# A change to a kernel

A Trainium2 kernel in Tile for eight cores. Each change is traced through the code before it is run; then its result is given, and at the end why.

## The inputs

From the reference program:

~~~python
kernel_name = 'mk_prb_d1_jaxref_r8_c0c512'
~~~

The reference program's inputs, by name, type and shape, before any split over the cores:

~~~text
L0_attn_hidden_states: bfloat16 [2, 512, 512]
L0_attn_qkv_w: bfloat16 [12288, 512]
L0_attn_out_w: bfloat16 [512, 4096]
L0_attn_gate_w: bfloat16 [4096, 512]
L0_attn_norm_w: bfloat16 [4096]
L0_ffn_W_base: bfloat16 [512, 512]
L0_ffn_b_base: bfloat16 [512]
L0_ffn_W_router: bfloat16 [8, 512]
L0_ffn_A: bfloat16 [8, 16, 512]
L0_ffn_B: bfloat16 [8, 512, 16]
~~~

## The kernel

This version passes the check below.

~~~python
import ml_dtypes
import numpy as np
from contextlib import ExitStack
import concourse.bass as bass
from concourse import mybir
F32 = mybir.dt.float32
BF16 = mybir.dt.bfloat16
AF = mybir.ActivationFunctionType
ALU = mybir.AluOpType
GROUPS = [list(range(8))]
ALL = ("core_a", "core_b", "hbm")
PIECES = [
    (0, (0, 1, 2, 3), 0, 512),
    (1, (0,), 0, 512),
    (1, (1,), 0, 512),
    (1, (2,), 0, 512),
    (1, (3,), 0, 256),
    (1, (3,), 256, 512),
]
ZP = [(0, (0, 1, 2, 3)), (1, (0, 1))]
def input_shard_spec():
    return {
        "L0_attn_qkv_w": (ALL, None),
        "L0_attn_gate_w": (ALL, None),
        "L0_attn_out_w": (None, ALL),
        "L0_attn_norm_w": (ALL,),
    }
def _slopes():
    h = np.arange(32, dtype=np.float64) + 1.0
    base = 1.0 / 2.0 ** (8.0 / 32)
    factor = 1.0 - 1 / (31 + 1e-05) + 1e-05
    return (base**h) * factor
def _decay_table():
    d = np.arange(256)[None, :] - np.arange(128)[:, None]
    e = np.exp(-_slopes()[None, :, None] * np.maximum(d, 0)[:, None, :]) * (d >= 0)[:, None, :]
    e = np.concatenate([e, e[:, :, 0:128]], axis=2)
    e = e.reshape(128, 8, 4, 384).transpose(1, 0, 2, 3)
    return np.ascontiguousarray(e).astype(ml_dtypes.bfloat16)
def _chunk_table():
    sl = _slopes().reshape(8, 1, 4, 1)
    qd = np.exp(-sl * (np.arange(256) + 1.0))
    qd = np.broadcast_to(qd, (8, 128, 4, 256)).reshape(8, 128, 1024)
    m = 128 * np.arange(2)[None, None, :, None] + np.arange(128)[None, :, None, None]
    kd = np.exp(-sl.reshape(8, 1, 1, 4) * (255.0 - m)).reshape(8, 128, 8)
    return np.concatenate([qd, kd], axis=2).astype(ml_dtypes.bfloat16)
def kernel(tc, ins, outs):
    nc = tc.nc
    x = ins["L0_attn_hidden_states"]
    qkv_w, gate_w = ins["L0_attn_qkv_w"], ins["L0_attn_gate_w"]
    out_w, norm_w = ins["L0_attn_out_w"], ins["L0_attn_norm_w"]
    W_base, b_base = ins["L0_ffn_W_base"], ins["L0_ffn_b_base"]
    W_router, A, B = ins["L0_ffn_W_router"], ins["L0_ffn_A"], ins["L0_ffn_B"]
    out = outs[0]
    decay_dram = nc.inline_tensor(_decay_table(), name="decay")
    chunk_dram = nc.inline_tensor(_chunk_table(), name="chunk")
    rp = np.arange(128) % 16
    sel_np = np.zeros((128, 4, 128), ml_dtypes.bfloat16)
    for j in range(4):
        sel_np[np.arange(128), j, 64 + 16 * j + rp] = 1.0
    selx_np = np.zeros((128, 4, 128), ml_dtypes.bfloat16)
    for c in range(4):
        selx_np[np.arange(128), c, 16 * c + rp] = 1.0
        selx_np[np.arange(128), c, 64 + 16 * c + rp] = 1.0
    sel_np = np.concatenate([sel_np[:, 0:2], selx_np], axis=1)
    sel_dram = nc.inline_tensor(sel_np.reshape(128, 768), name="selmat")
    with ExitStack() as ctx:
        cst = ctx.enter_context(tc.tile_pool(name="cst", bufs=1))
        wk = ctx.enter_context(tc.tile_pool(name="wk", bufs=2))
        ps = ctx.enter_context(
            tc.tile_pool(name="ps", bufs=2, space=bass.MemoryType.PSUM)
        )
        ctx.enter_context(tc.manual_schedule())
        BUFS = {"proj": 3, "sc": 2, "at": 2, "misc": 1}
        def psum(shape, dt, tag, name):
            return ps.tile(shape, dt, name=name, tag=tag, bufs=BUFS[tag])
        xt = [cst.tile([128, 512], BF16, name=f"xt{i}") for i in range(4)]
        xt2 = [cst.tile([128, 2, 512], BF16, name=f"xu{i}") for i in range(2)]
        W = cst.tile([128, 4, 4, 384], BF16, name="W")
        gT = cst.tile([128, 4, 512], BF16, name="gT")
        owT = cst.tile([128, 4, 512], BF16, name="owT")
        wbT = cst.tile([128, 4, 512], BF16, name="wbT")
        AT = cst.tile([128, 4, 144], BF16, name="AT")
        T = cst.tile([128, 4, 384], BF16, name="T")
        QK = cst.tile([128, 1032], BF16, name="QK")
        nc.sync.dma_start(out=xt[0][:], in_=x[0, 0:128, :])
        tiny = cst.tile([128, 1], F32, name="tiny")
        warm = cst.tile([128, 512], BF16, name="warm")
        nc.vector.memset(tiny[:], 0.0)
        nc.vector.memset(warm[:], 1.0)
        for j in range(1, 4):
            nc.scalar.dma_start(out=xt[j][:], in_=x[0, 128 * j : 128 * j + 128, :])
        nc.scalar.activation(tiny[:], tiny[:], AF.Silu)
        pid = nc.sync.partition_id()
        for h in range(4):
            nc.sync.dma_start_transpose(W[:, :, h], qkv_w[384 * h : 384 * h + 384, :])
        xo = cst.tile([128, 512], BF16, name="xo")
        sel = cst.tile([128, 6, 128], BF16, name="sel")
        nw = cst.tile([128, 4], BF16, name="nw")
        bb = cst.tile([128, 512], BF16, name="bb")
        wr = cst.tile([16, 512], BF16, name="wr")
        bn = cst.tile([128, 4, 8, 16], BF16, name="bn")
        BT = cst.tile([128, 4, 128], BF16, name="BT")
        def own_loads():
            for b in range(2):
                nc.sync.dma_start(
                    out=xo[64 * b : 64 * b + 64, :],
                    in_=x[b].rearrange("(j s p) c -> s j p c", j=4, s=8)[
                        bass.ds(pid, 1)
                    ].rearrange("s j p c -> (s j) p c"),
                )
        def mid_loads():
            for i in range(2):
                nc.sync.dma_start(
                    out=xt2[i][:],
                    in_=x[1, 256 * i : 256 * i + 256, :].rearrange("(t p) c -> p t c", p=128),
                )
            nc.sync.dma_start(
                out=T[:],
                in_=decay_dram[bass.ds(pid, 1)].rearrange("o p h c -> (o p) h c"),
            )
            own_loads()
            with nc.allow_non_contiguous_dma(reason="small"):
                nc.sync.dma_start(out=nw[:], in_=norm_w[:].rearrange("(h p) -> p h", p=128))
            nc.sync.dma_start_transpose(gT[:], gate_w[:, :])
            nc.sync.dma_start_transpose(owT[:], out_w[:, :])
            nc.sync.dma_start(
                out=QK[:], in_=chunk_dram[bass.ds(pid, 1)].rearrange("o p c -> (o p) c")
            )
        def bn_loads():
            with nc.allow_non_contiguous_dma(reason="small"):
                for ob in range(4):
                    nc.gpsimd.dma_start(
                        out=bn[:, ob],
                        in_=B[:, 128 * ob : 128 * ob + 128, :].rearrange("e p r -> p e r"),
                    )
        def late_loads():
            nc.gpsimd.memset(wr[:], 0.0)
            nc.gpsimd.dma_start(out=wr[0:8, :], in_=W_router[:, :])
            nc.sync.dma_start(
                out=sel[:], in_=sel_dram[:, :].rearrange("p (a m) -> p a m", a=6)
            )
            with nc.allow_non_contiguous_dma(reason="small"):
                nc.sync.dma_start(
                    out=bb[:],
                    in_=b_base[:].rearrange("(o c) -> o c", o=1).broadcast_to([128, 512]),
                )
            nc.sync.dma_start_transpose(AT[:, :, 0:128], A[:, :, :].rearrange("e r d -> (e r) d"))
            nc.sync.dma_start_transpose(AT[:, :, 128:144], wr[:])
            nc.sync.dma_start_transpose(wbT[:], W_base[:, :])
            nc.sync.dma_start_transpose(BT[:], bn[:].rearrange("p o e r -> p (o e r)"))
        ident = cst.tile([128, 128], BF16, name="ident")
        nc.gpsimd.affine_select(
            out=ident[:], in_=warm[:, 0:128], pattern=[[-1, 128]],
            compare_op=ALU.is_equal, fill=0.0, base=0, channel_multiplier=1,
        )
        mhalf = cst.tile([128, 1], F32, name="mhalf")
        nc.vector.memset(mhalf[:], -0.5)
        pwm = psum([128, 512], F32, "misc", "pwarm")
        NW = 8
        for i in range(NW):
            nc.tensor.matmul(
                pwm[:], warm[:, 0:128], warm[:], start=(i == 0), stop=(i == NW - 1)
            )
        xnT = [cst.tile([128, 4, 512], BF16, name=f"xnT{b}") for b in range(2)]
        xoT = cst.tile([128, 4, 128], BF16, name="xoT")
        def ln_stats(t):
            st = wk.tile([128, 6], F32, name="st", bufs=9)
            mv = wk.tile([128, 2], F32, name="mv", bufs=9)
            nc.vector.bn_stats(st[:], t)
            nc.vector.bn_aggr(mv[:], st[:])
            return mv
        def ln_rstd(mv):
            rs = wk.tile([128, 1], F32, name="rs", bufs=9)
            ve = wk.tile([128, 1], F32, name="ve", bufs=9)
            nc.vector.tensor_scalar(ve[:], mv[:, 1:2], 1e-5, None, op0=ALU.add)
            nc.gpsimd.tensor_tensor(rs[:], ve[:], mhalf[:], op=ALU.pow)
            return mv, rs
        def ln_norm(t, mr):
            mv, rs = mr
            xn = wk.tile([128, 512], BF16, name="xn", bufs=9)
            nc.vector.tensor_scalar(
                xn[:], t, mv[:, 0:1], rs[:], op0=ALU.subtract, op1=ALU.mult
            )
            return xn
        def transp(xn, t):
            for a in range(2):
                pt = psum([128, 2, 128], BF16, "sc", "pt")
                for k in range(2):
                    c = 128 * (2 * a + k)
                    nc.tensor.transpose(pt[:, k], xn[:, c : c + 128], ident[:])
                nc.scalar.copy(xnT[0][:, 2 * a : 2 * a + 2, t : t + 128], pt[:])
        q, v, s_ = {}, {}, {}
        tg = [cst.tile([128, 4, 512], F32, name=f"tg{b}") for b in range(2)]
        def proj_T(b, lhs, dest, func, scale):
            p = psum([128, 512], F32, "proj", "pp")
            for k in range(4):
                nc.tensor.matmul(
                    p[:], lhs(k), xnT[b][:, k], start=(k == 0), stop=(k == 3)
                )
            nc.scalar.activation(dest, p[:], func, scale=scale)
        def proj_v(b, j):
            p = psum([128, 4, 128], F32, "proj", "pv")
            for k in range(4):
                nc.tensor.matmul(
                    p[:], xnT[b][:, k, 128 * j : 128 * j + 128],
                    W[:, k, :, 256:384],
                    start=(k == 0), stop=(k == 3),
                )
            r = cst.tile([128, 4, 128], BF16, name=f"v{b}{j}")
            nc.scalar.activation(r[:], p[:], AF.Silu)
            v[b, j] = r
        KT = {
            (b, i): cst.tile([128, 2, 2, 256], BF16, name=f"K{b}{i}")
            for b in range(2) for i in range(2)
        }
        def kk(b, h, t):
            return KT[b, h // 2][:, t // 256, h % 2, t % 256 : t % 256 + 128]
        def silu_qk(b, h, o, p):
            if o == 0:
                q[b, h] = cst.tile([128, 512], BF16, name=f"q{b}{h}")
                nc.scalar.activation(q[b, h][:], p[:], AF.Silu)
            else:
                nc.scalar.activation(
                    KT[b, h // 2][:, :, h % 2], p[:].rearrange("p (a c) -> p a c", a=2), AF.Silu
                )
        def half_mm(p, h, o, t, w):
            for k in range(4):
                nc.tensor.matmul(
                    p, W[:, k, h, o : o + 128], xnT[0][:, k, t : t + w],
                    start=(k == 0), stop=(k == 3),
                )
        def half_out(p, h, o, c):
            if o == 0:
                if c == 0:
                    q[0, h] = cst.tile([128, 512], BF16, name=f"q0{h}")
                nc.scalar.activation(q[0, h][:, 256 * c : 256 * c + 256], p[:], AF.Silu)
            else:
                nc.scalar.activation(KT[0, h // 2][:, c, h % 2], p[:], AF.Silu)
        def proj_half(h, o, c):
            p = psum([128, 256], F32, "proj", "ph")
            half_mm(p[:], h, o, 256 * c, 256)
            half_out(p, h, o, c)
        def v_head(p, j, h):
            for k in range(4):
                nc.tensor.matmul(
                    p[:, h], xnT[0][:, k, 128 * j : 128 * j + 128], W[:, k, h, 256:384],
                    start=(k == 0), stop=(k == 3),
                )
        def proj_qk(b, h, o):
            p = psum([128, 512], F32, "proj", "pp")
            for k in range(4):
                nc.tensor.matmul(
                    p[:], W[:, k, h, o : o + 128], xnT[b][:, k], start=(k == 0), stop=(k == 3)
                )
            silu_qk(b, h, o, p)
        def proj_q(b, h):
            proj_qk(b, h, 0)
            q_dec(b, h)
        def proj_k(b, h):
            proj_qk(b, h, 128)
        def proj_g(b, h):
            proj_T(
                b, lambda k: gT[:, k, 128 * h : 128 * h + 128], tg[b][:, h], AF.Tanh, 0.5
            )
        def score(b, h, *chunks):
            for c in chunks:
                p = psum([128, 384], F32, "sc", "psc")
                t = 256 * c
                nc.tensor.matmul(
                    p[:, 0:256], kk(b, h, t), q[b, h][:, t : t + 256],
                    start=True, stop=True,
                )
                nc.tensor.matmul(
                    p[:, 256:384], kk(b, h, t + 128),
                    q[b, h][:, t + 128 : t + 256], start=True, stop=True,
                )
                s = wk.tile([128, 384], BF16, name=f"s{c}", tag=f"s{c}", bufs=8)
                nc.vector.tensor_tensor(s[:], p[:], T[:, h], op=ALU.mult)
                s_[b, c, h] = s
        kt, vd, qd, KV = {}, {}, {}, {}
        def k_tok(b, i):
            kt[b, i] = cst.tile([128, 4, 128], BF16, name=f"kt{b}{i}")
            nc.sync.dma_start_transpose(
                kt[b, i][:], KT[b, i][:, 0].rearrange("p h c -> p (h c)")
            )
        def q_dec(b, h):
            qd[b, h] = cst.tile([128, 256], BF16, name=f"qd{b}{h}")
            nc.gpsimd.tensor_tensor(
                qd[b, h][:], q[b, h][:, 256:512], QK[:, 256 * h : 256 * h + 256], op=ALU.mult
            )
        def v_dec(b, j):
            vd[b, j] = cst.tile([128, 4, 128], BF16, name=f"vd{b}{j}")
            nc.gpsimd.tensor_tensor(
                vd[b, j][:], v[b, j][:],
                QK[:, 1024 + 4 * j : 1028 + 4 * j]
                .rearrange("p (h o) -> p h o", o=1)
                .broadcast_to([128, 4, 128]),
                op=ALU.mult,
            )
        def state(b):
            p = psum([128, 4, 128], F32, "proj", "pkv")
            for h in range(4):
                for j in range(2):
                    nc.tensor.matmul(
                        p[:, h], kt[b, h // 2][:, 2 * (h % 2) + j], vd[b, j][:, h], start=(j == 0), stop=(j == 1)
                    )
            KV[b] = cst.tile([128, 4, 128], BF16, name=f"KV{b}")
            nc.scalar.copy(KV[b][:], p[:])
        y, sq, pa_ = {}, {}, {}
        def av(b, i, tag="at", hs=(0, 1, 2, 3)):
            n = len(hs)
            pa = psum([128, n, 128], F32, tag, "pa")
            for h in hs:
                c = i // 2
                ops = [(v[b, 2 * c][:, h], s_[b, c, h][:, 128 * (i % 2) : 128 * (i % 2) + 128])]
                if i % 2:
                    ops.append((v[b, i][:, h], s_[b, c, h][:, 256:384]))
                if c:
                    r = 128 * (i % 2)
                    ops.append((KV[b][:, h], qd[b, h][:, r : r + 128]))
                for m, (lt, rh) in enumerate(ops):
                    nc.tensor.matmul(
                        pa[:, h - hs[0]], lt, rh, start=(m == 0), stop=(m == len(ops) - 1)
                    )
            if hs[0] == 0:
                y[b, i] = wk.tile([128, 4, 128], BF16, name="y", bufs=4)
                sq[b, i] = wk.tile([128, 4, 128], BF16, name="sq", bufs=4)
            hr = slice(hs[0], hs[0] + n)
            nc.vector.scalar_tensor_tensor(
                y[b, i][:, hr], tg[b][:, hr, 128 * i : 128 * i + 128], 1.0, pa[:],
                op0=ALU.add, op1=ALU.mult,
            )
            pa_[b, i, hs[0]] = pa, hr
        pq_ = {}
        def square(b, i, h0=0):
            pa, hr = pa_[b, i, h0]
            nc.scalar.activation(sq[b, i][:, hr], pa[:], AF.Square)
        sa = {}
        def sumh(b, i):
            hf = wk.tile([128, 2, 128], BF16, name="hf", bufs=4)
            nc.vector.tensor_tensor(hf[:], sq[b, i][:, 0:2], sq[b, i][:, 2:4], op=ALU.add)
            sa[b, i] = hf
        def ssq(b, i):
            if i == 0:
                pq_[b] = psum([128, 4], F32, "misc", "pq")
            src = sa.get((b, i))
            n = 4 if src is None else 2
            if src is None:
                src = sq[b, i]
            for h in range(n):
                nc.tensor.matmul(
                    pq_[b][:, i : i + 1], src[:, h], warm[:, 0:1],
                    start=(h == 0), stop=(h == n - 1),
                )
        ow2 = cst.tile([128, 4, 512], BF16, name="ow2")
        nwf = cst.tile([128, 4], F32, name="nwf")
        def prep_ow():
            nc.vector.tensor_scalar(nwf[:], nw[:], 32.0, None, op0=ALU.mult)
            for h in range(4):
                nc.vector.tensor_scalar(
                    ow2[:, h], owT[:, h], nwf[:, h : h + 1], None, op0=ALU.mult
                )
        NE = range(len(PIECES))
        SH = [[128, len(js), hi - lo] for _, js, lo, hi in PIECES]
        po = [cst.tile(SH[e], BF16, name=f"po{e}") for e in NE]
        rc = [cst.tile(SH[e], BF16, name=f"rc{e}") if e else None for e in NE]
        rd = cst.tile([64, 512], BF16, name="rd")
        ev = [cst.tile(SH[e], BF16, name=f"ev{e}") for e in NE]
        zs = [cst.tile([128, len(js)], F32, name=f"zs{z}") for z, (_, js) in enumerate(ZP)]
        zrows = [slice(64 * b + 16 * js[0], 64 * b + 16 * js[-1] + 16) for b, js in ZP]
        zrt = [cst.tile([128, 8], F32, name=f"zr{z}") for z in range(len(ZP))]
        zr = [zrt[z][zrows[z], :] for z in range(len(ZP))]
        def outproj(b, j, c0=0, c1=512, tag="proj", eng="act"):
            for e, (pb, js, lo, hi) in enumerate(PIECES):
                if pb == b and j in js and lo <= c0 and c1 <= hi:
                    break
            p = psum([128, c1 - c0], F32, tag, "po")
            for h in range(4):
                nc.tensor.matmul(
                    p[:], y[b, j][:, h], ow2[:, h, c0:c1], start=(h == 0), stop=(h == 3)
                )
            dst = po[e][:, js.index(j), c0 - lo : c1 - lo]
            if eng == "act":
                nc.scalar.copy(dst, p[:])
            else:
                nc.vector.tensor_copy(dst, p[:])
        base = cst.tile([128, 512], F32, name="base")
        F = {}
        def ffn_b():
            ph = psum([128, 136], F32, "proj", "phl")
            for k in range(4):
                nc.tensor.matmul(ph[:], xoT[:, k], AT[:, k, 0:136], start=(k == 0), stop=(k == 3))
            lg = wk.tile([128, 8], F32, name="lg")
            hh = wk.tile([128, 128], F32, name="hh")
            nc.vector.tensor_copy(lg[:], ph[:, 128:136])
            nc.vector.tensor_copy(hh[:], ph[:, 0:128])
            mx = wk.tile([128, 8], F32, name="mx")
            ix = wk.tile([128, 8], mybir.dt.uint32, name="ix")
            nc.vector.max(out=mx[:], in_=lg[:])
            nc.vector.max_index(out=ix[:], in_max=mx[:], in_values=lg[:])
            ixf = wk.tile([128, 2], F32, name="ixf")
            nc.vector.tensor_copy(ixf[:], ix[:, 0:2])
            df = wk.tile([128, 1], F32, name="df")
            nc.vector.tensor_tensor(df[:], mx[:, 0:1], mx[:, 1:2], op=ALU.subtract)
            th = wk.tile([128, 1], F32, name="th")
            nc.scalar.activation(th[:], df[:], AF.Tanh, scale=0.5)
            io8 = wk.tile([128, 8], F32, name="io8")
            nc.gpsimd.iota(
                io8[:], pattern=[[1, 8]], base=0, channel_multiplier=0,
                allow_small_or_imprecise_dtypes=True,
            )
            xb = wk.tile([128, 512], F32, name="xb")
            nc.gpsimd.tensor_tensor(xb[:], xo[:], bb[:], op=ALU.add)
            F.update(th=th, io8=io8, xb=xb, hh=hh, ixf=ixf)
        def ffn_c():
            w12 = wk.tile([128, 2], F32, name="w12")
            nc.vector.tensor_scalar(w12[:, 0:1], F["th"][:], 1.0, None, op0=ALU.add)
            nc.vector.tensor_scalar(
                w12[:, 1:2], F["th"][:], -1.0, 1.0, op0=ALU.mult, op1=ALU.add
            )
            cb = wk.tile([128, 2, 8], F32, name="cb")
            for i in range(2):
                nc.vector.tensor_scalar(
                    cb[:, i], F["io8"][:], F["ixf"][:, i : i + 1], w12[:, i : i + 1],
                    op0=ALU.is_equal, op1=ALU.mult,
                )
            cmb = wk.tile([128, 8], F32, name="cmb")
            nc.vector.tensor_tensor(cmb[:], cb[:, 0], cb[:, 1], op=ALU.add)
            hw = wk.tile([128, 8, 16], BF16, name="hw")
            nc.vector.tensor_tensor(
                hw[:], F["hh"][:].rearrange("p (e r) -> p e r", e=8),
                cmb[:].rearrange("p (e o) -> p e o", o=1).broadcast_to([128, 8, 16]),
                op=ALU.mult,
            )
            F["hw"] = hw
        def ffn_d():
            pw = psum([128, 128], BF16, "proj", "pw")
            nc.tensor.transpose(pw[:], F["hw"][:].rearrange("p e r -> p (e r)"), ident[:])
            hwT = wk.tile([128, 128], BF16, name="hwT")
            nc.vector.tensor_copy(hwT[:], pw[:])
            pf = psum([128, 512], F32, "proj", "pf")
            for k in range(4):
                nc.tensor.matmul(pf[:], xoT[:, k], wbT[:, k], start=(k == 0), stop=False)
            nc.tensor.matmul(pf[:], hwT[:], BT[:].rearrange("p o c -> p (o c)"), start=False, stop=True)
            nc.vector.tensor_tensor(base[:], pf[:], F["xb"][:], op=ALU.add)
        rr = [cst.tile([128, 1], F32, name=f"rr{b}") for b in range(2)]
        def z_send(z):
            b, js = ZP[z]
            nc.vector.tensor_scalar(
                zs[z][:], pq_[b][:, js[0] : js[-1] + 1], 4096 * 1e-5 / 8, None, op0=ALU.add
            )
            s = SEMS.pop(0)
            inc = cc.remote_dma_broadcast_einops(
                zr[z], zs[z][:], remote_sem=s,
                rearrange="R (S p) j -> S (j p) R", sizes={"p": 16},
            )
            cc.wait_inc(s, inc, acquire=[zr[z]])
        def z_finish(z):
            b, js = ZP[z]
            o = zrows[z]
            ms = wk.tile([128, 1], F32, name="ms")
            nc.vector.tensor_reduce(
                ms[o, :], zr[z], axis=mybir.AxisListType.X, op=ALU.add
            )
            nc.gpsimd.tensor_tensor(rr[b][o, :], ms[o, :], mhalf[o, :], op=ALU.pow)
        zx = cst.tile([128, 2, 4], F32, name="zx")
        zxr = cst.tile([128, 8], F32, name="zxr")
        rrx = cst.tile([128, 1], F32, name="rrx")
        XR = {3: slice(0, 64), 4: slice(64, 128), 5: slice(64, 128)}
        bxt = [cst.tile([128, n, 128 // n], F32, name=f"bx{n}") for n in (1, 2)]
        bx = {3: bxt[0][:, 0], 4: bxt[1][:, 0], 5: bxt[1][:, 1]}
        rx = {
            e: cst.tile([128, (PIECES[e][3] - PIECES[e][2]) // 4], BF16, name=f"rx{e}")
            for e in (3, 4, 5)
        }
        def base_x(n):
            o = 64 * (n - 1)
            r = 96 + 16 * (n - 1)
            for c in range(4):
                nc.sync.dma_start(
                    out=bxt[n - 1][o + 16 * c : o + 16 * c + 16],
                    in_=base[r : r + 16, :].rearrange("p (n c f) -> p n c f", n=n, c=4)[:, :, c],
                )
        def zx_send():
            nc.vector.tensor_scalar(
                zx[:],
                pq_[1][:, 2:4].rearrange("p (j o) -> p j o", o=1).broadcast_to([128, 2, 4]),
                4096 * 1e-5 / 8, None, op0=ALU.add,
            )
            s = SEMS.pop(0)
            inc = cc.remote_dma_broadcast_einops(
                zxr[:], zx[:].rearrange("p j c -> p (j c)"), remote_sem=s,
                rearrange="R (S p) j -> S (j p) R", sizes={"p": 16},
            )
            cc.wait_inc(s, inc, acquire=[zxr[:]])
        def zx_finish():
            ms = wk.tile([128, 1], F32, name="msx")
            nc.vector.tensor_reduce(ms[:], zxr[:], axis=mybir.AxisListType.X, op=ALU.add)
            nc.gpsimd.tensor_tensor(rrx[:], ms[:], mhalf[:], op=ALU.pow)
        def reduce_x(e, tag):
            b, js, c0, c1 = PIECES[e]
            w = (c1 - c0) // 4
            pr = psum([128, w], F32, tag, "prx")
            for c in range(4):
                nc.tensor.matmul(
                    pr[:], sel[:, 2 + c], rc[e][:, 0, w * c : w * c + w],
                    start=(c == 0), stop=(c == 3),
                )
            o = XR[e]
            nc.vector.scalar_tensor_tensor(
                rx[e][o, :], pr[o, :], rrx[o, :], bx[e][o], op0=ALU.mult, op1=ALU.add
            )
        def gather_x(e, eng):
            s = SEMS.pop(0)
            dst = ev[e][:, 0].rearrange("p (c f) -> p c f", c=4)
            inc = cc.remote_dma_broadcast_einops(
                dst, rx[e][XR[e], :], remote_sem=s,
                repeat="R (c p) f -> S (R p) c f", sizes={"p": 16},
            )
            cc.wait_inc(s, inc, acquire=[dst])
            store(e, eng)
        def a2a(e):
            s = SEMS.pop(0)
            inc = cc.remote_dma_broadcast_einops(
                rc[e][:], po[e][:], remote_sem=s,
                rearrange="R (S p) j c -> S (R p) j c", sizes={"p": 16},
            )
            cc.wait_inc(s, inc, acquire=[rc[e][:]])
        res = [cst.tile([128, SH[e][2]], BF16, name=f"res{e}") for e in NE]
        def reduce(e, tag="sc"):
            b, js, c0, c1 = PIECES[e]
            pr = psum([128, c1 - c0], F32, tag, "pr")
            nc.tensor.matmul(pr[:], sel[:, js[0]], rc[e][:, 0], start=True, stop=True)
            lo = 64 * b + 32 * (js[0] // 2)
            o = slice(lo, lo + 32)
            nc.vector.scalar_tensor_tensor(
                res[e][o, :], pr[o, :], rr[b][o, 0:1], base[o, c0:c1],
                op0=ALU.mult, op1=ALU.add,
            )
        def scatter0():
            s = SEMS.pop(0)
            inc = cc.remote_dma_broadcast_einops(
                rd[:], po[0][:], remote_sem=s, op=ALU.add,
                reduce="R (S p) j c -> S (j p) c", sizes={"p": 16},
            )
            cc.wait_inc(s, inc, acquire=[rd[:]], acquire_for_writing=[po[0][:]])
        def reduce0():
            nc.vector.scalar_tensor_tensor(
                res[0][0:64, :], rd[:], rr[0][0:64, 0:1], base[0:64, :],
                op0=ALU.mult, op1=ALU.add,
            )
        def gather(e, eng=None):
            b, js, c0, c1 = PIECES[e]
            r0 = 64 * b + 16 * js[0]
            s = SEMS.pop(0)
            inc = cc.remote_dma_broadcast_einops(
                ev[e][:], res[e][r0 : r0 + 16 * len(js), :], remote_sem=s,
                repeat="R (j p) c -> S (R p) j c", sizes={"p": 16},
            )
            cc.wait_inc(s, inc, acquire=[ev[e][:]])
            if eng is not False:
                store(e, eng)
        def store(e, eng=None):
            b, js, c0, c1 = PIECES[e]
            (eng or nc.sync).dma_start(
                out=out[b, 128 * js[0] : 128 * js[-1] + 128, c0:c1].rearrange(
                    "(j q) c -> q j c", q=128
                ),
                in_=ev[e][:],
            )
        mv = [ln_stats(xt[0][:])]
        rs0 = ln_rstd(mv[0])
        mv.append(ln_stats(xt[1][:]))
        transp(ln_norm(xt[0][:], rs0), 0)
        rs1 = ln_rstd(mv[1])
        pv = [psum([128, 4, 128], F32, "at", "pv") for _ in range(2)]
        p0 = [psum([128, 256], F32, "proj", "ph") for _ in range(2)]
        def first(j, ks):
            t = slice(128 * j, 128 * j + 128)
            for k in ks:
                for o in (0, 128):
                    nc.tensor.matmul(
                        p0[o // 128][:, t], W[:, k, 0, o : o + 128], xnT[0][:, k, t],
                        start=(k == 0), stop=(k == 3),
                    )
                nc.tensor.matmul(
                    pv[j][:, 0], xnT[0][:, k, t], W[:, k, 0, 256:384],
                    start=(k == 0), stop=(k == 3),
                )
        first(0, (0, 1))
        transp(ln_norm(xt[1][:], rs1), 128)
        first(0, (2, 3))
        rs23 = []
        for j in (2, 3):
            mv.append(ln_stats(xt[j][:]))
            rs23.append(ln_rstd(mv[j]))
        for j in (2, 3):
            nc.sync.dma_start_transpose(
                xnT[0][:, :, 128 * j : 128 * j + 128], ln_norm(xt[j][:], rs23[j - 2])[:]
            )
        mid_loads()
        first(1, range(4))
        for o in (0, 128):
            half_out(p0[o // 128], 0, o, 0)
        for h in range(1, 4):
            proj_half(h, 0, 0)
            proj_half(h, 128, 0)
            for j in range(2):
                v_head(pv[j], j, h)
        for j in range(2):
            v[0, j] = cst.tile([128, 4, 128], BF16, name=f"v0{j}")
            nc.scalar.activation(v[0, j][:], pv[j][:], AF.Silu)
        k_tok(0, 0)
        k_tok(0, 1)
        XB = [xt2[0][:, 0], xt2[0][:, 1], xt2[1][:, 0], xt2[1][:, 1]]
        mst = [wk.tile([128, 6], F32, name="st", bufs=9) for _ in XB]
        mmv = [wk.tile([128, 2], F32, name="mv", bufs=9) for _ in XB]
        m = {}
        def b1_stage(i, a):
            if a == 0:
                nc.vector.bn_stats(mst[i][:], XB[i])
            elif a == 1:
                nc.vector.bn_aggr(mmv[i][:], mst[i][:])
            elif a == 2:
                m[i] = ln_rstd(mmv[i])
            else:
                nc.sync.dma_start_transpose(
                    xnT[1][:, :, 128 * i : 128 * i + 128], ln_norm(XB[i], m[i])[:]
                )
        for i, a in ((0, 0), (1, 0), (0, 1), (1, 1), (0, 2), (1, 2), (2, 0), (3, 0)):
            b1_stage(i, a)
        proj_half(0, 0, 1)
        proj_half(0, 128, 1)
        for i, a in ((2, 1), (0, 3), (3, 1), (1, 3), (2, 2), (3, 2)):
            b1_stage(i, a)
        for h in range(1, 3):
            proj_half(h, 0, 1)
            proj_half(h, 128, 1)
        score(0, 0, 0)
        b1_stage(2, 3)
        proj_half(3, 0, 1)
        proj_half(3, 128, 1)
        score(0, 1, 0)
        b1_stage(3, 3)
        proj_v(0, 2)
        score(0, 2, 0)
        mo = ln_rstd(ln_stats(xo[:]))
        for j in range(2):
            v_dec(0, j)
        for h in range(4):
            q_dec(0, h)
        bn_loads()
        proj_v(0, 3)
        score(0, 3, 0)
        nc.sync.dma_start_transpose(xoT[:], ln_norm(xo[:], mo)[:])
        late_loads()
        proj_g(0, 0)
        score(0, 0, 1)
        proj_g(0, 1)
        score(0, 1, 1)
        prep_ow()
        proj_g(0, 2)
        score(0, 2, 1)
        proj_g(0, 3)
        av(0, 0)
        av(0, 1)
        score(0, 3, 1)
        state(0)
        square(0, 0)
        square(0, 1)
        outproj(0, 0)
        outproj(0, 1)
        sumh(0, 0)
        sumh(0, 1)
        proj_k(1, 0)
        ssq(0, 0)
        ssq(0, 1)
        proj_k(1, 1)
        k_tok(1, 0)
        av(0, 2)
        square(0, 2)
        proj_k(1, 2)
        av(0, 3)
        square(0, 3)
        proj_k(1, 3)
        k_tok(1, 1)
        sumh(0, 2)
        outproj(0, 2)
        ssq(0, 2)
        sumh(0, 3)
        proj_q(1, 0)
        outproj(0, 3)
        ssq(0, 3)
        proj_q(1, 1)
        score(1, 0, 0)
        seen = cst.tile([1, 8], BF16, name="seen")
        for i, t in enumerate((wbT, BT, xoT, AT, owT, xnT[1], kt[0, 1], kt[1, 1])):
            nc.gpsimd.tensor_copy(seen[:, i : i + 1], t[0:1, 0, 0:1])
        with tc.collective(
            replica_groups=GROUPS, shared_outs=[rd[:], zr[0]], shared_ins=[po[0][:]], sems=2
        ) as cc:
            SEMS = list(cc.sems)
            z_send(0)
            scatter0()
            proj_q(1, 2)
            score(1, 0, 1)
            score(1, 1, 0)
            proj_q(1, 3)
            score(1, 1, 1)
            ffn_b()
            score(1, 2, 0)
            proj_v(1, 0)
            v_dec(1, 0)
            score(1, 2, 1)
            z_finish(0)
            ffn_c()
            proj_v(1, 1)
            v_dec(1, 1)
            score(1, 3, 0)
            proj_g(1, 0)
            score(1, 3, 1)
            ffn_d()
            proj_g(1, 1)
            state(1)
        with tc.collective(
            replica_groups=GROUPS,
            shared_outs=[t[:] for t in rc[1:] + ev + [zxr]] + zr[1:],
            sems=len(ZP) + 2 * len(PIECES) - 1,
        ) as cc:
            SEMS = list(cc.sems)
            reduce0()
            gather(0)
            base_x(1)
            base_x(2)
            proj_g(1, 2)
            proj_g(1, 3)
            av(1, 0)
            av(1, 1)
            square(1, 0)
            square(1, 1)
            proj_v(1, 2)
            outproj(1, 0)
            sumh(1, 0)
            ssq(1, 0)
            ssq(1, 1)
            z_send(1)
            a2a(1)
            proj_v(1, 3)
            z_finish(1)
            av(1, 2)
            square(1, 2)
            outproj(1, 1)
            a2a(2)
            reduce(1, "at")
            gather(1)
            av(1, 3, "sc", (0, 1))
            square(1, 3, 0)
            av(1, 3, "sc", (2, 3))
            square(1, 3, 2)
            outproj(1, 2, 0, 256)
            outproj(1, 2, 256, 512)
            ssq(1, 2)
            ssq(1, 3)
            zx_send()
            a2a(3)
            reduce(2, "at")
            outproj(1, 3, 0, 256)
            a2a(4)
            outproj(1, 3, 256, 512)
            zx_finish()
            a2a(5)
            gather(2, nc.scalar)
            for e in (3, 4, 5):
                reduce_x(e, "at" if e == 5 else "sc")
                gather_x(e, nc.scalar if e == 3 else nc.sync)
~~~

## The check

Each version is built for the chip and then run in the instruction-level simulator with its race detector on. The run must end, and the outputs must be finite and agree with the reference within bounds. A version can fail by a data race, a semaphore race, a deadlock, NaN or inf, wrong values, a read of memory that it has not written, or a refusal by the build. The simulator fills memory that was never written with NaN and refuses most reads of bytes that still belong to an earlier tile. Tile gives a tile its slot at its first write; tiles of one tag take their slots in the order in which the code first writes them, while other ready work may be reordered; a deadlock over slots is found when the kernel is built.

## Change 1, to the kernel above

~~~diff
--- before.py
+++ after.py
@@ -30,19 +30,17 @@
     base = 1.0 / 2.0 ** (8.0 / 32)
     factor = 1.0 - 1 / (31 + 1e-05) + 1e-05
     return (base**h) * factor
-def _decay_table():
-    d = np.arange(256)[None, :] - np.arange(128)[:, None]
-    e = np.exp(-_slopes()[None, :, None] * np.maximum(d, 0)[:, None, :]) * (d >= 0)[:, None, :]
-    e = np.concatenate([e, e[:, :, 0:128]], axis=2)
-    e = e.reshape(128, 8, 4, 384).transpose(1, 0, 2, 3)
-    return np.ascontiguousarray(e).astype(ml_dtypes.bfloat16)
-def _chunk_table():
+def _tables():
     sl = _slopes().reshape(8, 1, 4, 1)
-    qd = np.exp(-sl * (np.arange(256) + 1.0))
-    qd = np.broadcast_to(qd, (8, 128, 4, 256)).reshape(8, 128, 1024)
-    m = 128 * np.arange(2)[None, None, :, None] + np.arange(128)[None, :, None, None]
-    kd = np.exp(-sl.reshape(8, 1, 1, 4) * (255.0 - m)).reshape(8, 128, 8)
-    return np.concatenate([qd, kd], axis=2).astype(ml_dtypes.bfloat16)
+    t = np.arange(128)
+    d = (t[None, :] - t[:, None])[None, :, None, :]
+    dm = (np.exp(-sl * np.maximum(d, 0)) * (d >= 0)).reshape(8, 128, 512)
+    qd = np.broadcast_to(np.exp(-sl * (t + 1.0)), (8, 128, 4, 128)).reshape(8, 128, 512)
+    kd = np.exp(-sl[..., 0] * (127.0 - t)[None, :, None])
+    kl = np.concatenate([kd, np.broadcast_to(np.exp(-sl[..., 0] * 128.0), (8, 128, 4))], axis=2)
+    hi = kl.astype(ml_dtypes.bfloat16)
+    lo = kl - hi.astype(np.float64)
+    return np.concatenate([dm, qd, hi.astype(np.float64), lo], axis=2).astype(ml_dtypes.bfloat16)
 def kernel(tc, ins, outs):
     nc = tc.nc
     x = ins["L0_attn_hidden_states"]
@@ -51,8 +49,7 @@
     W_base, b_base = ins["L0_ffn_W_base"], ins["L0_ffn_b_base"]
     W_router, A, B = ins["L0_ffn_W_router"], ins["L0_ffn_A"], ins["L0_ffn_B"]
     out = outs[0]
-    decay_dram = nc.inline_tensor(_decay_table(), name="decay")
-    chunk_dram = nc.inline_tensor(_chunk_table(), name="chunk")
+    table_dram = nc.inline_tensor(_tables(), name="table")
     rp = np.arange(128) % 16
     sel_np = np.zeros((128, 4, 128), ml_dtypes.bfloat16)
     for j in range(4):
@@ -80,8 +77,8 @@
         owT = cst.tile([128, 4, 512], BF16, name="owT")
         wbT = cst.tile([128, 4, 512], BF16, name="wbT")
         AT = cst.tile([128, 4, 144], BF16, name="AT")
-        T = cst.tile([128, 4, 384], BF16, name="T")
-        QK = cst.tile([128, 1032], BF16, name="QK")
+        TQ = cst.tile([128, 1040], BF16, name="TQ")
+        kl = cst.tile([128, 8], F32, name="kl")
         nc.sync.dma_start(out=xt[0][:], in_=x[0, 0:128, :])
         tiny = cst.tile([128, 1], F32, name="tiny")
         warm = cst.tile([128, 512], BF16, name="warm")
@@ -115,17 +112,13 @@
                     in_=x[1, 256 * i : 256 * i + 256, :].rearrange("(t p) c -> p t c", p=128),
                 )
             nc.sync.dma_start(
-                out=T[:],
-                in_=decay_dram[bass.ds(pid, 1)].rearrange("o p h c -> (o p) h c"),
+                out=TQ[:], in_=table_dram[bass.ds(pid, 1)].rearrange("o p c -> (o p) c")
             )
             own_loads()
             with nc.allow_non_contiguous_dma(reason="small"):
                 nc.sync.dma_start(out=nw[:], in_=norm_w[:].rearrange("(h p) -> p h", p=128))
             nc.sync.dma_start_transpose(gT[:], gate_w[:, :])
             nc.sync.dma_start_transpose(owT[:], out_w[:, :])
-            nc.sync.dma_start(
-                out=QK[:], in_=chunk_dram[bass.ds(pid, 1)].rearrange("o p c -> (o p) c")
-            )
         def bn_loads():
             with nc.allow_non_contiguous_dma(reason="small"):
                 for ob in range(4):
@@ -210,18 +203,18 @@
             nc.scalar.activation(r[:], p[:], AF.Silu)
             v[b, j] = r
         KT = {
-            (b, i): cst.tile([128, 2, 2, 256], BF16, name=f"K{b}{i}")
+            (b, i): cst.tile([128, 4, 2, 128], BF16, name=f"K{b}{i}")
             for b in range(2) for i in range(2)
         }
         def kk(b, h, t):
-            return KT[b, h // 2][:, t // 256, h % 2, t % 256 : t % 256 + 128]
+            return KT[b, h // 2][:, t, h % 2]
         def silu_qk(b, h, o, p):
             if o == 0:
                 q[b, h] = cst.tile([128, 512], BF16, name=f"q{b}{h}")
                 nc.scalar.activation(q[b, h][:], p[:], AF.Silu)
             else:
                 nc.scalar.activation(
-                    KT[b, h // 2][:, :, h % 2], p[:].rearrange("p (a c) -> p a c", a=2), AF.Silu
+                    KT[b, h // 2][:, :, h % 2], p[:].rearrange("p (a c) -> p a c", a=4), AF.Silu
                 )
         def half_mm(p, h, o, t, w):
             for k in range(4):
@@ -235,7 +228,10 @@
                     q[0, h] = cst.tile([128, 512], BF16, name=f"q0{h}")
                 nc.scalar.activation(q[0, h][:, 256 * c : 256 * c + 256], p[:], AF.Silu)
             else:
-                nc.scalar.activation(KT[0, h // 2][:, c, h % 2], p[:], AF.Silu)
+                nc.scalar.activation(
+                    KT[0, h // 2][:, 2 * c : 2 * c + 2, h % 2],
+                    p[:].rearrange("p (a c) -> p a c", a=2), AF.Silu,
+                )
         def proj_half(h, o, c):
             p = psum([128, 256], F32, "proj", "ph")
             half_mm(p[:], h, o, 256 * c, 256)
@@ -262,62 +258,75 @@
             proj_T(
                 b, lambda k: gT[:, k, 128 * h : 128 * h + 128], tg[b][:, h], AF.Tanh, 0.5
             )
-        def score(b, h, *chunks):
-            for c in chunks:
-                p = psum([128, 384], F32, "sc", "psc")
-                t = 256 * c
-                nc.tensor.matmul(
-                    p[:, 0:256], kk(b, h, t), q[b, h][:, t : t + 256],
+        def score(b, h):
+            p = psum([128, 4, 128], F32, "sc", "psc")
+            for t in range(4):
+                nc.tensor.matmul(
+                    p[:, t], kk(b, h, t), q[b, h][:, 128 * t : 128 * t + 128],
                     start=True, stop=True,
                 )
-                nc.tensor.matmul(
-                    p[:, 256:384], kk(b, h, t + 128),
-                    q[b, h][:, t + 128 : t + 256], start=True, stop=True,
-                )
-                s = wk.tile([128, 384], BF16, name=f"s{c}", tag=f"s{c}", bufs=8)
-                nc.vector.tensor_tensor(s[:], p[:], T[:, h], op=ALU.mult)
-                s_[b, c, h] = s
+            s = wk.tile([128, 4, 128], BF16, name="s", bufs=8)
+            nc.vector.tensor_tensor(
+                s[:], p[:],
+                TQ[:, 128 * h : 128 * h + 128]
+                .rearrange("p (o c) -> p o c", o=1)
+                .broadcast_to([128, 4, 128]),
+                op=ALU.mult,
+            )
+            s_[b, h] = s
         kt, vd, qd, KV = {}, {}, {}, {}
         def k_tok(b, i):
-            kt[b, i] = cst.tile([128, 4, 128], BF16, name=f"kt{b}{i}")
+            kt[b, i] = cst.tile([128, 6, 128], BF16, name=f"kt{b}{i}")
             nc.sync.dma_start_transpose(
-                kt[b, i][:], KT[b, i][:, 0].rearrange("p h c -> p (h c)")
+                kt[b, i][:], KT[b, i][:, 0:3].rearrange("p t h c -> p (t h c)")
             )
         def q_dec(b, h):
-            qd[b, h] = cst.tile([128, 256], BF16, name=f"qd{b}{h}")
+            qd[b, h] = cst.tile([128, 3, 128], BF16, name=f"qd{b}{h}")
             nc.gpsimd.tensor_tensor(
-                qd[b, h][:], q[b, h][:, 256:512], QK[:, 256 * h : 256 * h + 256], op=ALU.mult
-            )
-        def v_dec(b, j):
+                qd[b, h][:],
+                q[b, h][:, 128:512].rearrange("p (t c) -> p t c", t=3),
+                TQ[:, 512 + 128 * h : 640 + 128 * h]
+                .rearrange("p (o c) -> p o c", o=1)
+                .broadcast_to([128, 3, 128]),
+                op=ALU.mult,
+            )
+        def v_dec(b, j, eng="dve"):
             vd[b, j] = cst.tile([128, 4, 128], BF16, name=f"vd{b}{j}")
-            nc.gpsimd.tensor_tensor(
-                vd[b, j][:], v[b, j][:],
-                QK[:, 1024 + 4 * j : 1028 + 4 * j]
-                .rearrange("p (h o) -> p h o", o=1)
-                .broadcast_to([128, 4, 128]),
-                op=ALU.mult,
-            )
-        def state(b):
+            if eng == "pool":
+                nc.gpsimd.tensor_tensor(
+                    vd[b, j][:], v[b, j][:],
+                    kl[:, 0:4].rearrange("p (h o) -> p h o", o=1).broadcast_to([128, 4, 128]),
+                    op=ALU.mult,
+                )
+                return
+            for h in range(4):
+                nc.vector.tensor_scalar(
+                    vd[b, j][:, h], v[b, j][:, h], kl[:, h : h + 1], None, op0=ALU.mult
+                )
+        def state(b, j):
             p = psum([128, 4, 128], F32, "proj", "pkv")
             for h in range(4):
-                for j in range(2):
-                    nc.tensor.matmul(
-                        p[:, h], kt[b, h // 2][:, 2 * (h % 2) + j], vd[b, j][:, h], start=(j == 0), stop=(j == 1)
-                    )
-            KV[b] = cst.tile([128, 4, 128], BF16, name=f"KV{b}")
-            nc.scalar.copy(KV[b][:], p[:])
+                nc.tensor.matmul(
+                    p[:, h], kt[b, h // 2][:, 2 * j + h % 2], vd[b, j][:, h],
+                    start=True, stop=True,
+                )
+            KV[b, j] = cst.tile([128, 4, 128], BF16, name=f"KV{b}{j}")
+            if j == 0:
+                nc.scalar.copy(KV[b, j][:], p[:])
+                return
+            for h in range(4):
+                nc.vector.scalar_tensor_tensor(
+                    KV[b, j][:, h], KV[b, j - 1][:, h], kl[:, 4 + h : 5 + h], p[:, h],
+                    op0=ALU.mult, op1=ALU.add,
+                )
         y, sq, pa_ = {}, {}, {}
         def av(b, i, tag="at", hs=(0, 1, 2, 3)):
             n = len(hs)
             pa = psum([128, n, 128], F32, tag, "pa")
             for h in hs:
-                c = i // 2
-                ops = [(v[b, 2 * c][:, h], s_[b, c, h][:, 128 * (i % 2) : 128 * (i % 2) + 128])]
-                if i % 2:
-                    ops.append((v[b, i][:, h], s_[b, c, h][:, 256:384]))
-                if c:
-                    r = 128 * (i % 2)
-                    ops.append((KV[b][:, h], qd[b, h][:, r : r + 128]))
+                ops = [(v[b, i][:, h], s_[b, h][:, i])]
+                if i:
+                    ops.append((KV[b, i - 1][:, h], qd[b, h][:, i - 1]))
                 for m, (lt, rh) in enumerate(ops):
                     nc.tensor.matmul(
                         pa[:, h - hs[0]], lt, rh, start=(m == 0), stop=(m == len(ops) - 1)
@@ -354,12 +363,8 @@
                 )
         ow2 = cst.tile([128, 4, 512], BF16, name="ow2")
         nwf = cst.tile([128, 4], F32, name="nwf")
-        def prep_ow():
-            nc.vector.tensor_scalar(nwf[:], nw[:], 32.0, None, op0=ALU.mult)
-            for h in range(4):
-                nc.vector.tensor_scalar(
-                    ow2[:, h], owT[:, h], nwf[:, h : h + 1], None, op0=ALU.mult
-                )
+        def prep_ow(h):
+            nc.scalar.activation(ow2[:, h], owT[:, h], AF.Copy, scale=nwf[:, h : h + 1])
         NE = range(len(PIECES))
         SH = [[128, len(js), hi - lo] for _, js, lo, hi in PIECES]
         po = [cst.tile(SH[e], BF16, name=f"po{e}") for e in NE]
@@ -633,39 +638,44 @@
         proj_half(0, 128, 1)
         for i, a in ((2, 1), (0, 3), (3, 1), (1, 3), (2, 2), (3, 2)):
             b1_stage(i, a)
-        for h in range(1, 3):
-            proj_half(h, 0, 1)
-            proj_half(h, 128, 1)
-        score(0, 0, 0)
+        nc.vector.tensor_tensor(kl[:], TQ[:, 1024:1032], TQ[:, 1032:1040], op=ALU.add)
+        for j in range(2):
+            v_dec(0, j, "pool")
+        proj_half(1, 0, 1)
+        proj_half(1, 128, 1)
+        score(0, 0)
+        proj_half(2, 0, 1)
+        proj_half(2, 128, 1)
         b1_stage(2, 3)
+        score(0, 1)
+        b1_stage(3, 3)
         proj_half(3, 0, 1)
         proj_half(3, 128, 1)
-        score(0, 1, 0)
-        b1_stage(3, 3)
         proj_v(0, 2)
-        score(0, 2, 0)
+        score(0, 2)
         mo = ln_rstd(ln_stats(xo[:]))
-        for j in range(2):
-            v_dec(0, j)
         for h in range(4):
             q_dec(0, h)
         bn_loads()
         proj_v(0, 3)
-        score(0, 3, 0)
+        score(0, 3)
+        v_dec(0, 2)
+        nc.vector.tensor_scalar(nwf[:], nw[:], 32.0, None, op0=ALU.mult)
         nc.sync.dma_start_transpose(xoT[:], ln_norm(xo[:], mo)[:])
         late_loads()
         proj_g(0, 0)
-        score(0, 0, 1)
+        prep_ow(0)
         proj_g(0, 1)
-        score(0, 1, 1)
-        prep_ow()
+        prep_ow(1)
+        state(0, 0)
         proj_g(0, 2)
-        score(0, 2, 1)
+        prep_ow(2)
+        state(0, 1)
         proj_g(0, 3)
         av(0, 0)
+        prep_ow(3)
         av(0, 1)
-        score(0, 3, 1)
-        state(0)
+        state(0, 2)
         square(0, 0)
         square(0, 1)
         outproj(0, 0)
@@ -692,7 +702,7 @@
         outproj(0, 3)
         ssq(0, 3)
         proj_q(1, 1)
-        score(1, 0, 0)
+        score(1, 0)
         seen = cst.tile([1, 8], BF16, name="seen")
         for i, t in enumerate((wbT, BT, xoT, AT, owT, xnT[1], kt[0, 1], kt[1, 1])):
             nc.gpsimd.tensor_copy(seen[:, i : i + 1], t[0:1, 0, 0:1])
@@ -703,25 +713,22 @@
             z_send(0)
             scatter0()
             proj_q(1, 2)
-            score(1, 0, 1)
-            score(1, 1, 0)
+            score(1, 1)
             proj_q(1, 3)
-            score(1, 1, 1)
             ffn_b()
-            score(1, 2, 0)
+            score(1, 2)
             proj_v(1, 0)
             v_dec(1, 0)
-            score(1, 2, 1)
             z_finish(0)
+            score(1, 3)
             ffn_c()
             proj_v(1, 1)
             v_dec(1, 1)
-            score(1, 3, 0)
             proj_g(1, 0)
-            score(1, 3, 1)
+            state(1, 0)
             ffn_d()
             proj_g(1, 1)
-            state(1)
+            state(1, 1)
         with tc.collective(
             replica_groups=GROUPS,
             shared_outs=[t[:] for t in rc[1:] + ev + [zxr]] + zr[1:],
@@ -739,6 +746,7 @@
             square(1, 0)
             square(1, 1)
             proj_v(1, 2)
+            v_dec(1, 2)
             outproj(1, 0)
             sumh(1, 0)
             ssq(1, 0)
@@ -747,6 +755,7 @@
             a2a(1)
             proj_v(1, 3)
             z_finish(1)
+            state(1, 2)
             av(1, 2)
             square(1, 2)
             outproj(1, 1)
~~~

### Trace

1. Diff, in order.
 - `_tables()` replaces two tables with one of 1040 columns: dm 512, qd 512, hi 8, lo 8.
 - `T` and `QK` become `TQ` [128,1040] plus `kl` [128,8] F32, with one load in `mid_loads`.
 - `KT` goes from [128,2,2,256] to [128,4,2,128]. `kk`, `silu_qk` and `half_out` are re-indexed.
 - `score` covers four 128-token chunks in one `psc` tile. Tags `s0`/`s1` become `s`, bufs=8.
 - `k_tok` reads `KT[b, i][:, 0:3]` into [128,6,128].
 - `q_dec` makes three chunks. `v_dec` gains a vector form. `state(b, j)` is a recurrence over j. `av` takes one diagonal term and one state term.
 - `prep_ow(h)` moves to ScalarE.
 - The call order changes from `proj_half(0, 128, 1)` on, and in both collectives.

2. Table shapes. `sl` is (8,1,4,1) and `d` is (1,128,1,128), so dm is (8,128,4,128), reshaped to 512 columns. `qd` is (8,1,4,128) broadcast to 512. `kd` is (8,1,4) times (1,128,1), giving (8,128,4); with the 128-step decay it is 8 wide. The sum is 512+512+8+8 = 1040, which equals `TQ`. `kl` adds columns 1024:1032 and 1032:1040, so hi plus lo. The shapes agree.

3. Score. For t=0, `kk(b,h,0)` is `KT[..][:, 0, h%2]`, [128,128]; for t=3 the query slice is 384:512. The tile is 4·128·4 = 2048 bytes, one bank. Each matmul writes its own columns with `start=True`. Per the Trainium skill's PSUM page, a first matmul clears bits over the bank, not data; no later matmul accumulates onto these columns, so the four results survive. `s` is written eight times in all (two b, four h) with eight slots, so no slot is waited for.

4. Writes of `KT` for b=0. Does each call fill what its readers expect? `half_out(p, h, 128, c)` writes `2 * c : 2 * c + 2`. With c=0 it writes chunks 0 and 1; with c=1, chunks 2 and 3. `p[:]` viewed with a=2 is [128,2,128], which matches.

5. Reads of `KT` for b=0 by `k_tok`. The source is `KT[b, i][:, 0:3].rearrange("p t h c -> p (t h c)")`, 3·2·128 = 768 columns: chunks 0, 1 and 2. Who writes chunk 2 before that read? Code order up to it:
 - `half_out(p0[o // 128], 0, o, 0)`: head 0, c=0, chunks 0 and 1.
 - `proj_half(h, 128, 0)` for h=1,2,3: chunks 0 and 1.
 - then `k_tok(0, 0)` and `k_tok(0, 1)`.
 - only later `proj_half(0, 128, 1)`, and heads 1, 2 and 3 with c=1.
 The previous `KT[b, i][:, 0]` was the first 256 tokens of both heads, fully written by c=0. The new range adds tokens 256–383.

6. Are the two `k_tok(0, ...)` calls moved? The hunk starting at old line 354 goes from 12 lines to 8 with new start 363, leaving an offset of 5. The next starts at 633 and becomes 638, the same offset, and its first lines are already `proj_half(0, 128, 1)`. Nothing between is altered, so the calls stand before every c=1 key projection, and the later hunks contain no second `k_tok(0, ...)`.

7. Could Tile's ordering rescue it? Dependencies follow the order in which accesses are traced. The transpose reads chunk 2 while no earlier instruction has written it; the later ACT write becomes a write after a read and must wait for the transpose. So on every schedule the DMA reads 256 columns (chunk 2, two heads) of never-written bytes in each of `K00` and `K01`. `cst` has bufs=1 and each of these tiles has its own name, so no earlier write of these bytes appears either; the simulator holds NaN there.

8. Are the bad values consumed? `state(0, 2)` takes `kt[0, h // 2][:, 4 + h % 2]`, exactly the transposed chunk 2. `KV[0, 2]` is then `KV[0,1]*decay + p` with NaN in `p`, and `av(0, 3)` multiplies it by `qd[0,h][:, 2]`. NaN would reach `y[0,3]`, the output projection and the scatter. The unwritten read comes first; NaN in the output is its consequence.

9. b=1 keys. `k_tok(1, 0)` follows `proj_k(1, 0)` and `proj_k(1, 1)`, whose `silu_qk` writes all four chunks; `k_tok(1, 1)` follows heads 2 and 3. Complete.

10. `kl` and the decays. `kl` is written on VectorE after the `TQ` load is issued and before `v_dec(0, j, "pool")`; Tile supplies the waits. `v_dec(0, 2)` follows `proj_v(0, 2)`; `v_dec(1, 2)` follows `proj_v(1, 2)`, ahead of `state(1, 2)`. The Pool forms read SBUF only.

11. `state` for j=1,2: `scalar_tensor_tensor` has `KV[b, j - 1]` in SBUF, `kl` as an F32 pointer scalar, and one PSUM input. The PSUM page allows one tensor input from PSUM. For b=0 the states 0, 1, 2 precede the `av` calls for 1, 2, 3; for b=1 `state(1, 1)` precedes `av(1, 2)` and `state(1, 2)` precedes `av(1, 3)`. Ordered.

12. `prep_ow`: `nwf` is written before `proj_g(0, 0)`, and all four heads are done before `outproj(0, 0)`. The scale is a per-partition pointer, which the ScalarE page allows.

13. Space per partition: tables fall about 3 KiB, `s` falls 4 KiB; `kt`, `qd` and `vd` grow 2 KiB each and `KV` 4 KiB. Net growth is about 3 KiB; the full total is not formed here.

14. Weighing. One certain fault: `k_tok(0, 0)` and `k_tok(0, 1)` read chunk 2 before it is written, on all schedules, with the ordering locked in by the read itself. The forecast is failure by a read of never-written memory; if the simulator lets the copy through, the same fault would surface as NaN in batch 0, token block 3.

Verdict before the run: it reads memory that it has not written, or goes out of bounds (chance of passing: 3 in 100).

### Result

The version read memory that it had not written, or went out of bounds.

~~~text
concourse.bass_interp.WorkerFailure: Worker process crashed during simulation: 1 (exit code 1), 2 (exit code 1), 3 (exit code 1), 4 (exit code 1), 5 (exit code 1), 6 (exit code 1), 7 (exit code 1), 8 (exit code 1)
Worker 1 raised RuntimeError: Attempt to read data for sbuf tensor K00_158 (id: 35) accessed memory that's partially uninitialized
(The other workers' errors are in this exception's `raised`, and on stderr.)
~~~

## Trying a fix

Steps 5 to 7 found this fault: the message's `K00_158` is `KT[0, 0]`, whose chunk 2 is unwritten at `k_tok(0, 0)`. The same slip sits in `k_tok(0, 1)`. Each call must follow the `c=1` key projections of its two heads.

~~~diff
--- before.py
+++ after.py
@@ -616,6 +616,4 @@
             v[0, j] = cst.tile([128, 4, 128], BF16, name=f"v0{j}")
             nc.scalar.activation(v[0, j][:], pv[j][:], AF.Silu)
-        k_tok(0, 0)
-        k_tok(0, 1)
         XB = [xt2[0][:, 0], xt2[0][:, 1], xt2[1][:, 0], xt2[1][:, 1]]
         mst = [wk.tile([128, 6], F32, name="st", bufs=9) for _ in XB]
@@ -644,4 +642,5 @@
         proj_half(1, 0, 1)
         proj_half(1, 128, 1)
+        k_tok(0, 0)
         score(0, 0)
         proj_half(2, 0, 1)
@@ -652,4 +651,5 @@
         proj_half(3, 0, 1)
         proj_half(3, 128, 1)
+        k_tok(0, 1)
         proj_v(0, 2)
         score(0, 2)
~~~

Heads 0 and 1 have all four chunks before `k_tok(0, 0)`, and heads 2 and 3 before `k_tok(0, 1)`; `state(0, 0)` still comes later. No tile is added, and the version was already built, so space is settled. The order on the sync queue changes but follows the code, so no cycle of waits appears. What remains is a hidden fault in the new recurrence or the collectives, which looks unlikely. Chance of passing: 88 in 100.

The patched version passed the check.

The pass confirms that both batch 0 transposes now come after the writers of chunk 2; it was not run on a chip. The patch cures the fault, since each call stands right after the last key half it reads. Those transposes now stand behind batch 1 transposes on the sync queue. Neither moved call was tested alone.

## Why change 1 failed

The rule comes from the check: a DMA transpose's read of SBUF bytes that were never written is refused. Before the change the source was `KT[b, i][:, 0]`, tokens 0 to 255 of two heads, which the c=0 halves fill, so the early calls were safe.

A chip would be harmed too (not run): the transpose would copy leftover bytes into `kt`, `state(0, 2)` reads that block as `2 * j + h % 2`, and `av(0, 3)` uses the result.

The trace in hindsight. The forecast was right, and by the true cause. Step 5 decided it by listing the writers of chunk 2 before the two early calls. Step 6 proved from the hunk offsets that those calls had not moved, and step 7 showed that no schedule could repair the order.

Recounted, these hold: 768 source columns, of which 256 are unwritten, for each of the two tiles; 1040 table columns; eight `s` tiles in eight slots. Step 13's net growth is 3120 bytes per partition, before any padding.

The simulator stopped at the read itself, so the NaN path of step 8 stays not run. The other checks, on the recurrence, `kl` and `prep_ow`, agree with the pass of the patched version, which keeps those lines.

To carry over. When a change widens what an instruction reads, such as the source of a transpose or copy, and its calls stay in place, list the writers of every added index that come before each call, and do so per batch, because here batch 1 was already complete while batch 0 was filled in halves.
